# A change to a kernel

A Trainium2 kernel in Tile. Each change is traced through the code before it is run; then its result is given, and at the end why.

## The kernel

This version passes the check below. Parts that the changes do not touch are left out, as marked.

~~~python
from contextlib import ExitStack
from itertools import chain
import concourse.bass as bass
import concourse.tile as tile
from concourse import mybir
from concourse.bass import ds, ts
from concourse.masks import make_identity
from concourse._compat import with_exitstack
FP = mybir.dt.float32
BF = mybir.dt.bfloat16
F16 = mybir.dt.float16
I32 = mybir.dt.int32
U8 = mybir.dt.uint8
AF = mybir.ActivationFunctionType
ALU = mybir.AluOpType
AX = mybir.AxisListType
ET = mybir.EngineType
PSUM = bass.MemoryType.PSUM
DRAM = bass.MemoryType.DRAM
P = 128
D = 128
DE = 64
H = 8
EPS = 1e-5
SLOPE = 0.2
SUPER = 8
WIN = 42
QUAD = 4
LAG = 11
RING = 66
RROWS = 16
PEAKS = (3, 6)
SPARE = 2
OTHER = 960
STR = 5
DIG = 10
PIECE = 100
ROW = 2 * D + 1
MARK = 2048.0
MAGIC = float(3 << 22)
NGRP = 4
AHEAD_GRP = 6
NB = 4
FIRST = 2
AHEAD = 190
CHUNKS = (0.3, 0.271, 0.242, 0.187)
BECAUSE = "worked out within these bounds on the chip"
def _ceil(a, b):
    return -(-a // b)
def interleave(*jobs):
    jobs = [[g, max(n, 1), 0] for g, n in jobs]
    while jobs:
        job = min(jobs, key=lambda j: (j[2] + 0.5) / j[1])
        try:
            next(job[0])
            job[2] += 1
        except StopIteration:
            jobs.remove(job)
def some_steps(job, n):
    for _ in range(n):
        next(job, None)
        yield
class Later:
    def __init__(self):
        self.now = 0
        self.todo = {}
    def after(self, steps, job):
        self.todo.setdefault(self.now + steps, []).append(job)
    def step(self):
        self.now += 1
        for job in self.todo.pop(self.now, []):
            job()
    def rest(self):
        while self.todo:
            self.step()
            yield
@with_exitstack
def kernel_body(ctx: ExitStack, tc: tile.TileContext, n_edges, x, src, dst, ea, w_nv, w_qt, w_kt,
                    w_et, a1, a2, rows, cols, b2, out):
    nc = tc.nc
    NP = x.shape[0]
    NTN = NP // P
    NT = src.shape[1]
    NG = NT // SUPER
    NBIN = DIG * DIG
# ... lines 86 to 88 left out
    for i, share in enumerate(CHUNKS):
        n = NG - g0 if i == len(CHUNKS) - 1 else max(1, round(NG * share))
        mean = (min((g0 + n) * SUPER * P, n_edges) - g0 * SUPER * P) / NTN
        tiles = _ceil(int(mean + 3.75 * mean ** 0.5) + 1, P)
        chunks.append((g0, n, tiles, NTN * tiles))
        g0 += n
    NC = len(chunks)
    most_tiles = max(ct for _, _, ct, _ in chunks)
    blocks = []
    for c, (_, _, ct, _) in enumerate(chunks):
        for b in range(NTN):
            blocks.append((c, b, ct, _ceil(ct, QUAD), blocks[-1][4] + blocks[-1][3] if blocks else 0))
        assert 2 * QUAD >= ct > QUAD or 3 * QUAD >= ct > 2 * QUAD
    const = ctx.enter_context(tc.tile_pool(name="const", bufs=1))
    keep = ctx.enter_context(tc.tile_pool(name="keep", bufs=1))
    dram = ctx.enter_context(tc.tile_pool(name="dram", bufs=1, space=DRAM))
    hn_tab = dram.tile([NP, D], FP, name="hn_tab")
    q_tab = dram.tile([NP, 3 * D], BF, name="q_tab")
    kv_tab = dram.tile([NP, 6 * D], BF, name="kv_tab")
    off_d = dram.tile([NT, P], U8, name="off_d")
    pl_d = dram.tile([4 * most_tiles, P], U8, name="pl_d")
    qrow_d = dram.tile([P, NT], I32, name="qrow_d")
    flag_d = dram.tile([P, NT], FP, name="flag_d")
    hist_d = dram.tile([STR * DIG, STR * DIG], FP, name="hist_d")
    tabs = []
    for c in range(2):
        sizes = [t + min(n * SUPER, OTHER) for _, n, _, t in chunks[c::2]]
        assert chunks[c][3] >= max(t for _, _, _, t in chunks[c::2])
        tabs.append(dram.tile([max(sizes) * P, ROW], FP, name=f"tab{c}"))
    late = ctx.enter_context(tc.tile_pool(name="late", bufs=1))
    def clear_ends(c):
        ct = chunks[c][2]
        k = min(SPARE, ct)
        for b in range(NTN):
            nc.sync.dma_start(out=tabs[c % 2][(b * ct + ct - k) * P:(b + 1) * ct * P, :].rearrange("(p j) r -> p (j r)", p=P),
                             in_=blank[:, 0:k * ROW])
            yield
    ident = const.tile([P, P], FP, name="ident")
    make_identity(nc, ident)
    ident_b = const.tile([P, P], BF, name="ident_b")
    nc.vector.tensor_copy(ident_b, ident)
    minus_b = const.tile([P, P], BF, name="minus_b")
    nc.vector.tensor_scalar(minus_b, ident, -1.0, None, op0=ALU.mult)
    ones = const.tile([P, P], FP, name="ones")
    nc.vector.memset(ones, 1.0)
    scratch = ExitStack()
    once = scratch.enter_context(tc.tile_pool(name="once", bufs=1))
    first = once.tile([P, P], FP, name="first")
# ... lines 137 to 140 left out
    first_b = const.tile([P, P], F16, name="first_b")
    nc.vector.tensor_copy(first_b, first)
    rest_b = const.tile([P, P], F16, name="rest_b")
    nc.vector.tensor_sub(rest_b, ones, first)
    def iota(name, n, base, step, mult, kind=FP, p=P, pattern=None):
        i = once.tile([p, n], I32, name=name + "_i")
        nc.gpsimd.iota(i, pattern=pattern or [[step, n]], base=base, channel_multiplier=mult)
        f = const.tile([p, n], kind, name=name)
        nc.vector.tensor_copy(f, i)
        return f
    slot_of = [iota(f"slot_of{c}", ct, 0, 1, ct) for c, (_, _, ct, _) in enumerate(chunks)]
    filled = [late.tile([P, NTN], FP, name=f"filled{c}") for c in range(3)]
    iota_f = iota("iota_f", P, 1, 1, 0)
    bins_f = iota("bins_f", NBIN, 0, 1, 0)
    bins_b = const.tile([P, NBIN, STR], BF, name="bins_b")
# ... lines 156 to 158 left out
    third = const.tile([P, 1], FP, name="third")
# ... lines 160 to 164 left out
    a2_sb = const.tile([P, 32], FP, name="a2_sb")
    nc.vector.memset(a2_sb, 0.0)
    nc.scalar.dma_start(out=a2_sb[:, :H], in_=a2)
    b2_col = const.tile([P, 1], FP, name="b2_col")
    bend, line = (1.0 - SLOPE) / 2.0, (1.0 + SLOPE) / (1.0 - SLOPE)
    nc.vector.tensor_scalar(a2_sb, a2_sb, bend / H, None, op0=ALU.mult)
    nc.vector.tensor_reduce(a2_sb[:, H:H + 1], a2_sb[:, 0:H], AX.X, ALU.add)
    nc.vector.tensor_scalar(a2_sb[:, H:H + 1], a2_sb[:, H:H + 1], line, None, op0=ALU.mult)
    w_ea = const.tile([P, 2, D], FP, name="w_ea")
    cp = ctx.enter_context(tc.tile_pool(name="count", bufs=2))
    ip = ctx.enter_context(tc.tile_pool(name="plan", bufs=1))
    ps_c = ctx.enter_context(tc.tile_pool(name="ps_c", bufs=1, space=PSUM))
    ps_t = ctx.enter_context(tc.tile_pool(name="ps_t", bufs=1, space=PSUM))
    t_bank = ps_t.tile([P, 512], FP, name="t_bank")
    with tc.tile_pool(name="bias_row", bufs=1) as bp:
        b2_row = bp.tile([1, 4, 32], FP, name="b2_row")
        nc.vector.memset(b2_row, 0.0)
# ... lines 182 to 187 left out
        nc.vector.tensor_copy(b2_col, t_bank[:, 0:1])
    setup = ctx.enter_context(ExitStack())
    setup.enter_context(tc.manual_schedule(engines={ET.SP}))
    early = ExitStack()
    xp = early.enter_context(tc.tile_pool(name="index", bufs=1))
    raw_src = xp.tile([P, NT], I32, name="raw_src")
    nc.sync.dma_start(out=raw_src, in_=src)
    raw_dst = xp.tile([P, NT], I32, name="raw_dst")
    nc.sync.dma_start(out=raw_dst, in_=dst)
    nc.vector.memset(w_ea, 0.0)
    place1 = keep.tile([P, NT], BF, name="place1")
    block = keep.tile([P, NT], BF, name="block")
    base_i = keep.tile([1, NG], I32, name="base_i")
    trips = keep.tile([1, NC + 1], I32, name="trips")
    left = keep.tile([P, 1], FP, name="left")
    nc.vector.memset(left, 0.0)
    t_end = n_edges // P
    live = keep.tile([P, NT - t_end + 1], FP, name="live")
    slots = {}
    tps = early.enter_context(tc.tile_pool(name="off_ps", bufs=2, space=PSUM))
    def indices():
        f = xp.tile([P, NT], FP, name="f")
        nc.vector.tensor_copy(f, raw_src)
        whole = xp.tile([P, NT], FP, name="whole")
# ... lines 212 to 219 left out
        if t_end < NT:
            e_i = xp.tile([P, NT - t_end], I32, name="e_i")
            nc.gpsimd.iota(e_i, pattern=[[P, NT - t_end]], base=t_end * P, channel_multiplier=1)
            nc.vector.tensor_scalar(live[:, :NT - t_end], e_i, float(n_edges), None, op0=ALU.is_lt)
        offset = xp.tile([P, NT], FP, name="offset")
        nc.vector.tensor_copy(offset, raw_dst)
        head = xp.tile([1, NG], FP, name="head")
        bound_i = xp.tile([1, NG], I32, name="bound_i")
        nc.gpsimd.iota(bound_i, pattern=[[AHEAD, NG]], base=FIRST * NB * P - WIN, channel_multiplier=0)
        bound = xp.tile([1, NG], FP, name="bound")
        nc.vector.tensor_scalar(bound, bound_i, float(NP - WIN), None, op0=ALU.min)
# ... lines 231 to 236 left out
        inside = xp.tile([P, NT], FP, name="whole")
# ... lines 238 to 243 left out
        off_b = xp.tile([P, NT], BF, name="off_b")
        nc.vector.tensor_scalar(offset, offset, -1.0, float(WIN), op0=ALU.max, op1=ALU.min)
        nc.vector.tensor_scalar(off_b, offset, 1.0, None, op0=ALU.add)
        off_t = xp.tile([P, _ceil(NT, P), P], U8, name="off_t")
        for t0 in range(0, NT, 8 * P):
            m = min(8 * P, NT - t0)
            off_ps = tps.tile([P, 8, P], BF, name="tp")
# ... lines 251 to 265 left out
    x_c, hn_c, kv_c, q_c = (v.rearrange("(t p) d -> p t d", p=P) for v in (x, hn_tab, kv_tab, q_tab))
    win_loads = []
    start_of = {}
    def count(c):
        g0, n, _, _ = chunks[c]
        hist = ps_c.tile([P, 512], FP, name="run")
        opened = False
        wide = 5 * STR
        first_tile, last_tile = g0 * SUPER, (g0 + n) * SUPER
        for p0 in range(first_tile, last_tile, PIECE):
            w = min(PIECE, last_tile - p0)
            deep = ip.tile([P, PIECE], FP, name="deep")
            nc.vector.tensor_scalar(deep[:, :w], block[:, p0:p0 + w], 0.5, 1.0 / DIG, op0=ALU.add, op1=ALU.mult)
            nc.vector.tensor_scalar(deep[:, :w], deep[:, :w], -0.5, None, op0=ALU.add)
            nc.vector.tensor_scalar(deep[:, :w], deep[:, :w], MAGIC, None, op0=ALU.add)
            hi = cp.tile([P, PIECE], BF, name="hi")
            if w % STR:
                nc.vector.memset(hi, -1.0)
            nc.vector.tensor_scalar(hi[:, :w], deep[:, :w], -MAGIC, None, op0=ALU.add)
            lo = ip.tile([P, PIECE], BF, name="lo")
            if w % STR:
                nc.vector.memset(lo, -1.0)
            nc.vector.scalar_tensor_tensor(lo[:, :w], hi[:, :w], -float(DIG), block[:, p0:p0 + w],
                                           op0=ALU.mult, op1=ALU.add)
            for t0 in range(0, w, wide):
                groups = _ceil(min(wide, w - t0), STR)
                both = cp.tile([P, NBIN, STR], F16, name="one").rearrange("p a b -> p (a b)")
                two = []
                for i, v in enumerate((hi, lo)):
                    o = both[:, i * wide * DIG:(i + 1) * wide * DIG].rearrange("p (g b k) -> p g b k", b=DIG, k=STR)
                    nc.vector.tensor_tensor(
                        o[:, :groups], v[:, t0:t0 + groups * STR].rearrange("p (g k) -> p g k", k=STR).unsqueeze(2)
                        .to_broadcast([P, groups, DIG, STR]),
                        bins_b[:, :DIG, :].unsqueeze(1).to_broadcast([P, groups, DIG, STR]), op=ALU.is_equal)
                    two.append(o)
                yield
                for g in range(groups):
                    nc.tensor.matmul(hist[:STR * DIG, 0:STR * DIG], lhsT=two[0][:, g].rearrange("p b k -> p (b k)"),
                                     rhs=two[1][:, g].rearrange("p b k -> p k b"),
                                     start=not opened, stop=False, skip_group_check=True)
                    opened = True
        hist_sb = ip.tile([STR * DIG, STR * DIG], FP, name="hist_sb")
        nc.vector.tensor_copy(hist_sb, hist[:STR * DIG, :STR * DIG])
        nc.sync.dma_start(out=hist_d, in_=hist_sb)
        yield
    def plan(c):
        ct = chunks[c][2]
        whole = ip.tile([1, STR, NBIN], FP, name="whole_h")
        for s in range(STR):
            nc.sync.dma_start(out=whole[:, s, :].rearrange("p (a b) -> p a b", b=DIG),
                              in_=hist_d.rearrange("(a k) c -> a k c", k=STR)[:, s, s * DIG:(s + 1) * DIG].unsqueeze(0))
        yield
        start_of[c] = ip.tile([1, STR * NBIN], FP, name="start_of")
        so = start_of[c].rearrange("p (b s) -> p s b", s=STR)
        nc.vector.memset(so[:, 0, :], 0.0)
        for s in range(1, STR):
            nc.vector.tensor_add(so[:, s, :], so[:, s - 1, :], whole[:, s - 1, :])
        least = ip.tile([1, 2], FP, name="least")
        total = whole[:, STR - 1, :]
        nc.vector.tensor_add(total, so[:, STR - 1, :], whole[:, STR - 1, :])
        nc.vector.tensor_reduce(least[:, 1:2], total, AX.X, ALU.max)
        nc.vector.tensor_scalar(least[:, 1:2], least[:, 1:2], MARK, 1e6, op0=ALU.is_ge, op1=ALU.mult)
        nc.vector.tensor_scalar(start_of[c], start_of[c], least[:, 1:2], None, op0=ALU.add)
        nc.vector.tensor_scalar(total, total, least[:, 1:2], None, op0=ALU.subtract)
        if c < 2:
            nc.vector.tensor_reduce(least[:, 0:1], total[:, 0:NTN], AX.X, ALU.min)
            nc.vector.tensor_scalar(trips[:, c:c + 1], least[:, 0:1], float((ct - min(SPARE, ct)) * P), float(NTN),
                                    op0=ALU.is_lt, op1=ALU.mult)
        bank = ps_c.tile([P, 512], FP, name="run")
        nc.tensor.matmul(bank[:, 0:NTN], lhsT=ones[0:1, :], rhs=total[:, 0:NTN], start=True, stop=True)
        nc.vector.tensor_copy(filled[c % 3], bank[:, 0:NTN])
        yield
    def clear_rest(c):
        ct = chunks[c][2]
        rest = ct - min(SPARE, ct)
        if rest > 0:
            turns = nc.values_load(trips[0:1, c:c + 1], min_val=0, max_val=NTN, skip_runtime_bounds_check_because=BECAUSE)
            with tc.For_i(0, turns, 1) as b:
                for j in range(rest):
                    nc.sync.dma_start(out=tabs[c % 2][ds(b * (ct * P) + j * P, P), :], in_=blank[:, 0:ROW])
    def values(row, engine, high):
        return nc.values_load_multi_w_load_instructions(
            row, engines=[engine], min_val=0, max_val=high, skip_runtime_bounds_check_because=BECAUSE)[1]
    def place_slots(c):
        g0, n, ct, tiles = chunks[c]
        nt = n * SUPER
        batch = 8 * STR
        slots[c] = [late.tile([P, batch], I32, name=f"slots{c % 2}_{k}") for k in range(_ceil(nt, batch))]
        flags = {}
        first_none = max(0, t_end - g0 * SUPER)
        run = ps_c.tile([P, 512], FP, name="run")
# ... lines 357 to 360 left out
        def select(t0):
            m = min(STR, nt - t0)
            one = cp.tile([P, NBIN, STR], F16, name="one")
            nc.vector.tensor_tensor(
                one[:, :, :m], bins_b[:, :, :m],
                block[:, g0 * SUPER + t0:g0 * SUPER + t0 + m].unsqueeze(1).to_broadcast([P, NBIN, m]), op=ALU.is_equal)
            ones_of[t0] = one[:, :, :m]
        def add(t0, matrix):
            o = ones_of[t0]
            nc.tensor.matmul(strips[:, :, :o.shape[2]], lhsT=matrix, rhs=o, start=False, stop=False, skip_group_check=True)
        to_put = []
        def put_flags():
            for t0, t1, rank in to_put:
                nc.sync.dma_start(out=flag_d[:, g0 * SUPER + t0:g0 * SUPER + t1], in_=rank[:, :t1 - t0])
            to_put.clear()
        def settle(t0, t1):
# ... lines 377 to 380 left out
            rank = cp.tile([P, 8 * STR], FP, name="rank")
# ... lines 382 to 384 left out
            to = cp.tile([P, 8 * STR], FP, name="to")
# ... lines 386 to 392 left out
            some = cp.tile([P, 1], FP, name="some")
            nc.vector.tensor_reduce(some, rank[:, :m], AX.X, ALU.add)
            nc.vector.tensor_add(left, left, some)
            to_put.append((t0, t1, rank))
        select(0)
        for t0 in range(0, nt, STR):
# ... lines 399 to 404 left out
            if t0 == done:
                flags[t0] = cp.tile([P, batch], FP, name="num")
# ... lines 407 to 414 left out
        put_flags()
    def ready(c):
        yield from count(c)
        yield from plan(c)
        yield from place_slots(c)
    def ready_steps(c):
        nt = chunks[c][1] * SUPER
        return _ceil(nt, 5 * STR) + 4 + 2 * _ceil(nt, STR)
    def ready_enough():
        return ready_steps(0) - 2 * _ceil(chunks[0][1] * SUPER, STR) + 2 * 2 * 8 + 1
    def nodes():
        xts, hns, partss, parts2s, tpos, hTs, means, sqs, rs, mp = {}, {}, {}, {}, {}, {}, {}, {}, {}, {}
        size = {b: min(NB, NTN - b * NB) for b in range(_ceil(NTN, NB))}
        def load(b):
            n = size[b]
            xts[b] = np_.tile([P, NB, D], FP, name="xt")
            nc.sync.dma_start(out=xts[b][:, :n, :], in_=x_c[:, b * NB:b * NB + n, :])
        def centre(b):
            n, y = size[b], xts[b][:, :size[b], :]
            mean = np_.tile([P, NB], FP, name="mean_n")
            nc.vector.tensor_reduce(mean[:, :n], y, AX.X, ALU.add)
            nc.vector.tensor_scalar(mean[:, :n], mean[:, :n], 1.0 / D, None, op0=ALU.mult)
            nc.vector.tensor_sub(y, y, mean[:, :n].unsqueeze(2).to_broadcast([P, n, D]))
        def square(b):
            n = size[b]
            sqs[b] = np_.tile([P, NB, D], FP, name="sq_n")
            nc.scalar.activation(sqs[b][:, :n, :], xts[b][:, :n, :], AF.Square)
        def spread(b):
            n = size[b]
            var = np_.tile([P, NB], FP, name="var_n")
            nc.vector.tensor_reduce(var[:, :n], sqs.pop(b)[:, :n, :], AX.X, ALU.add)
            rs[b] = np_.tile([P, NB], FP, name="rstd_n")
            nc.vector.tensor_scalar(rs[b][:, :n], var[:, :n], 1.0 / D, EPS, op0=ALU.mult, op1=ALU.add)
        def root(b):
            nc.scalar.activation(rs[b][:, :size[b]], rs[b][:, :size[b]], AF.Sqrt)
        def scale(b):
            n, y = size[b], xts[b][:, :size[b], :]
            r = rs.pop(b)
            nc.vector.reciprocal(r[:, :n], r[:, :n])
            nc.vector.tensor_mul(y, y, r[:, :n].unsqueeze(2).to_broadcast([P, n, D]))
        def turn(b):
            tpos[b] = tps.tile([P, NB, P], FP, name="tp")
            xt = xts.pop(b)
            for j in range(size[b]):
                nc.tensor.transpose(tpos[b][:, j, :], xt[:, j, :], ident)
        def relu(b):
            n = size[b]
            hTs[b] = np_.tile([P, NB, P], FP, name="hT")
            nc.scalar.activation(hTs[b][:, :n, :], tpos.pop(b)[:, :n, :], AF.Relu)
            hns[b] = np_.tile([P, NB, D], FP, name="hn")
            partss[b] = np_.tile([P, NB, 3, D], BF, name="parts")
            parts2s[b] = np_.tile([P, NB, 3, 2 * D], BF, name="parts2")
        def project(b, j):
            mp[b, j] = mps.tile([P, 4, D], FP, name="mp")
            nc.tensor.matmul(mp[b, j].rearrange("p a d -> p (a d)"), lhsT=hTs[b][:, j, :],
                             rhs=w_all.rearrange("p a d -> p (a d)"), start=True, stop=False, skip_group_check=True)
        def biases(b, j):
            m = mp[b, j]
            nc.vector.tensor_add(m[:, 1:4:2, :], m[:, 1:4:2, :], bias_all[:, 1:4:2, :])
            nc.vector.tensor_add(hns[b][:, j, :], m[:, 0, :], bias_all[:, 0, :])
        def part(b, j, s):
            nc.scalar.activation(parts2s[b][:, j, s, :], mp[b, j][:, 2:4, :], AF.Copy)
            if s < 2:
                nc.vector.tensor_copy(partss[b][:, j, s, :], mp[b, j][:, 1, :])
            else:
                nc.scalar.activation(partss[b][:, j, s, :], mp[b, j][:, 1, :], AF.Copy)
        def take(b, j, s):
            nc.tensor.matmul(mp[b, j][:, 2:4, :], lhsT=minus_b, rhs=parts2s[b][:, j, s, :], start=False, stop=False,
                             skip_group_check=True)
            nc.tensor.matmul(mp[b, j][:, 1, :], lhsT=minus_b, rhs=partss[b][:, j, s, :], start=False, stop=s == 1,
                             skip_group_check=True)
        def store(b):
            t0, n = b * NB, size[b]
            i = nc.scalar.dma_start(out=kv_c[:, t0:t0 + n, :], in_=parts2s.pop(b)[:, :n].rearrange("p t s d -> p t (s d)"))
            for other in win_loads:
                tc.declare_no_dep(i.ins, other, reason="windows before lie in nodes that were done by then")
            nc.scalar.dma_start(out=hn_c[:, t0:t0 + n, :], in_=hns.pop(b)[:, :n, :])
            nc.scalar.dma_start(out=q_c[:, t0:t0 + n, :], in_=partss.pop(b)[:, :n].rearrange("p t s d -> p t (s d)"))
            stored[0] += n
        when = {}
        def at(t, order, job, *args):
            when.setdefault(t, []).append((order, len(when.get(t, ())), job, args))
        for b in size:
            t = 10 * b
            at(t - 22, 9, load, b)
            for k, job in enumerate((centre, square, spread, root, scale)):
                at(t - 8 + k, 8, job, b)
            at(t - 2, 0, turn, b)
            at(t - 1, 0, relu, b)
            for j in range(size[b]):
                u = t + 5 * (j // 2) + 2 * (j % 2)
                at(u, 3, project, b, j)
                at(u + 1, 3, biases, b, j)
                for s in range(3):
                    at(u + 2 + 2 * s, 4, part, b, j, s)
                    if s < 2:
                        at(u + 3 + 2 * s, 2, take, b, j, s)
            at(t + 15, 7, store, b)
        for t in range(min(when), max(when) + 1):
            for _, _, job, args in sorted(when.get(t, []), key=lambda j: j[:2]):
                job(*args)
            yield
    stored = [0]
    acc = ctx.enter_context(tc.tile_pool(name="acc", bufs=1)).tile([P, NTN, D], FP, name="acc")
    most = late.tile([P, 1], FP, name="most")
    sums = late.tile([P, 1], FP, name="sums")
    less_of = [late.tile([P, NTN], FP, name=f"less_of{c}") for c in range(2)]
    nothing = late.tile([P, 1], FP, name="nothing")
    nc.vector.memset(nothing, 1e30)
    sums_of = [late.tile([P, NTN], FP, name=f"sums_of{c}") for c in range(2)]
    def sum_chunk(c, most_in):
        less = less_of[c % 2]
        nc.scalar.activation(most_in, less, AF.Exp, bias=less[:, NTN - 1:NTN], scale=-1.0)
        if c > 0:
            fade = late.tile([P, 1], FP, name="fade_sums")
            nc.scalar.activation(fade, less_of[1 - c % 2][:, NTN - 1:NTN], AF.Exp, bias=less[:, NTN - 1:NTN], scale=-1.0)
        nc.vector.tensor_mul(sums_of[c % 2], sums_of[c % 2], most_in)
        part = late.tile([P, 1], FP, name="part_sums")
        nc.vector.tensor_reduce(part if c > 0 else sums, sums_of[c % 2], AX.X, ALU.add)
        if c > 0:
            nc.vector.scalar_tensor_tensor(sums, sums, fade, part, op0=ALU.mult, op1=ALU.add)
    def newest(top_of, old, new, pool):
        top = pool.tile([P, 1], FP, name="top")
        nc.vector.tensor_reduce(top, top_of, AX.X, ALU.max)
        nc.tensor.transpose(t_bank[0:1, 0:P], top, ident)
        top1 = pool.tile([1, 1], FP, name="top1")
        nc.vector.tensor_reduce(top1, t_bank[0:1, 0:P], AX.X, ALU.max)
        nc.tensor.matmul(t_bank[:, 0:1], lhsT=ones[0:1, :], rhs=top1, start=True, stop=True)
        shift = pool.tile([P, 2], FP, name="shift")
# ... lines 544 to 546 left out
        fade = pool.tile([P, 1], FP, name="fade")
        nc.scalar.activation(fade, shift[:, 1:2], AF.Exp, bias=shift[:, 0:1], scale=1.0)
        return fade, shift[:, 0:1]
    main = ctx.enter_context(ExitStack())
    rring = main.enter_context(tc.tile_pool(name="pr", bufs=1)).tile([P, RROWS, ROW], FP, name="row")
    p2 = main.enter_context(tc.tile_pool(name="p2", bufs=3))
    p1 = main.enter_context(tc.tile_pool(name="p1", bufs=2))
    ps_row = main.enter_context(tc.tile_pool(name="ps_row", bufs=2, space=PSUM))
    weights = setup.enter_context(tc.tile_pool(name="weights", bufs=1))
    blank = weights.tile([P, SPARE * ROW], FP, name="blank")
    nc.vector.memset(blank, 0.0)
    w_all = weights.tile([P, 4, D], FP, name="w_all")
    bias_all = weights.tile([P, 4, D], FP, name="bias_all")
    row_bc = weights.tile([P, 3, D], FP, name="row_bc")
    for i in range(3):
        nc.scalar.dma_start(out=row_bc[:, i, :], in_=rows[i:i + 1, :].to_broadcast([P, D]))
    with tc.tile_pool(name="prep", bufs=1) as prep, tc.tile_pool(name="prep_ps", bufs=1, space=PSUM) as pps:
        nc.sync.dma_start(out=w_all[:, 0, :], in_=w_nv[0])
        nc.sync.dma_start(out=w_all[:, 3, :], in_=w_nv[1])
        a1_sb = prep.tile([P, 3, D], FP, name="a1_sb")
        nc.sync.dma_start(out=a1_sb, in_=a1.rearrange("(s p) d -> p s d", p=P))
        wt = prep.tile([P, 3, D], FP, name="wt")
        for i, w in enumerate((w_qt, w_kt, w_et)):
            nc.sync.dma_start(out=wt[:, i, :], in_=w)
        col = prep.tile([P, 3], FP, name="col")
        nc.sync.dma_start(out=col, in_=cols)
        fold = pps.tile([P, 4, D], FP, name="fold")
# ... lines 574 to 578 left out
        colb = prep.tile([P, 3, P], FP, name="colb")
        for i in range(3):
            nc.vector.tensor_copy(colb[:, i, :], col[:, i:i + 1].to_broadcast([P, P]))
        bias_ps = pps.tile([P, D], FP, name="bias_ps")
# ... lines 583 to 588 left out
        mean = prep.tile([P, 4], FP, name="mean_w")
        for i, m in enumerate((w_all, bias_all)):
            nc.vector.tensor_reduce(mean[:, 2 * i:2 * i + 2], m[:, 0:4:3, :], AX.X, ALU.add)
            nc.vector.tensor_scalar(mean[:, 2 * i:2 * i + 2], mean[:, 2 * i:2 * i + 2], 1.0 / D, None, op0=ALU.mult)
            nc.vector.tensor_sub(m[:, 0:4:3, :], m[:, 0:4:3, :],
                                 mean[:, 2 * i:2 * i + 2].unsqueeze(2).to_broadcast([P, 2, D]))
    np_ = setup.enter_context(tc.tile_pool(name="nodes", bufs=2))
    tps = setup.enter_context(tc.tile_pool(name="t_ps", bufs=1, space=PSUM))
    mps = setup.enter_context(tc.tile_pool(name="m_ps", bufs=3, space=PSUM))
    node_steps = nodes()
    def nodes_for(g):
        while stored[0] * P < min(NP, FIRST * NB * P + AHEAD * g):
            next(node_steps)
    def first_nodes():
        while stored[0] < FIRST * NB and next(node_steps, 0) is None:
            yield
    first_ready = ready(0)
    clears = clear_ends(0)
    for _ in some_steps(clears, NTN // 2):
        pass
    interleave((some_steps(first_ready, ready_enough()), ready_enough()), (first_nodes(), 22 + 10 * FIRST + 5),
               (clears, NTN - NTN // 2))
    def scatter(c, g, k, row, sent):
        g0 = chunks[c][0]
        m = min(P, n_edges - (g * SUPER + k) * P)
        if m > 0:
            t = (g - g0) * SUPER + k
            i = nc.gpsimd.indirect_dma_start(
                out=tabs[c % 2][:, :], out_offset=bass.IndirectOffsetOnAxis(ap=slots[c][t // (8 * STR)][:m, t % (8 * STR):t % (8 * STR) + 1], axis=0),
                in_=row[:m, :], in_offset=None)
            for other in sent[-OTHER + 1:]:
                tc.declare_no_dep(i.ins, other, reason="every edge has a slot of its own")
            sent.append(i.ins)
    halves = SUPER // 2
    def first_stage(c):
        g0, n, _, _ = chunks[c]
# ... lines 625 to 629 left out
        def load(g):
            i = g - g0
            ea_g = p2.tile([P, halves * P], FP, name="ea_t")
# ... lines 633 to 635 left out
            kv = p2.tile([3 * WIN, 2 * D], BF, name="kv")
            nodes_for(g - g0 if c == 0 else NG)
            i = nc.sync.dma_start(out=kv, in_=win_v[ds(state["bases"][i % 8] * 3, 3 * WIN), :])
            win_loads.append(i.ins)
            offs = p2.tile([3 * WIN, SUPER * P], U8, name="offs")
            nc.sync.dma_start(out=offs, in_=off_d[g * SUPER:(g + 1) * SUPER, :].rearrange("t e -> (t e)").unsqueeze(0)
                              .to_broadcast([3 * WIN, SUPER * P]))
            got[g] = ea_g, kv, offs
        def select(g):
            ea_g, kv, offs = got[g]
            sel = p1.tile([3 * WIN, SUPER * P], BF, name="sel")
            nc.vector.tensor_scalar(sel, offs, third[:3 * WIN, :], None, op0=ALU.is_equal)
            got[g] = ea_g, kv, sel
        def evict(g, k, bank):
            at = ((g - g0) * halves + k) * 2 % RROWS
            row = rring[:, at:at + 2, :]
            if k % 2 == 0:
                nc.scalar.activation(rring[:, at:at + 4, 0:1].rearrange("p (k b) r -> p k (b r)", b=2),
                                     place1[:, g * SUPER:(g + 1) * SUPER].rearrange("p (b k) -> p k b", b=2)[:, k:k + 2, :],
                                     AF.Copy)
            nc.scalar.activation(row[:, :, 1:ROW], bank, AF.Copy)
            for b in range(2):
                scatter(c, g, b * halves + k, row[:, b, :], sent)
        load(g0)
        if n > 1:
            load(g0 + 1)
        select(g0)
        for g in range(g0, g0 + n):
            for k in range(halves):
                later.step()
                ea_g, kv, sel = got[g]
                bank = ps_row.tile([P, 2, 2 * D], FP, name="row_ps")
# ... lines 668 to 673 left out
                if k == 0 and g + 2 < g0 + n:
                    load(g + 2)
                if k == 1 and g + 1 < g0 + n:
                    select(g + 1)
                if c == 0:
                    next(node_steps, None)
                yield
        yield from later.rest()
    def second_stage():
        rows_of, qws, plss, state = {}, {}, {}, {}
        held = pb.tile([P, RING, ROW], FP, name="rows_of")
        state["s_ps"] = ps_s.tile([P, 512], FP, name="s_ps")
        nc.vector.memset(state["s_ps"], 0.0)
        def load(i):
            c, b, ct, _, _ = blocks[i]
            rows_of[i] = held[:, place_of[i]:place_of[i] + ct, :]
            nc.sync.dma_start(out=rows_of[i],
                              in_=tabs[c % 2][b * ct * P:(b + 1) * ct * P, :].rearrange("(p j) r -> p j r", p=P))
            qws[i] = ps.tile([P, 3 * D], BF, name="qw")
            nc.sync.dma_start(out=qws[i], in_=q_tab.rearrange("(p t) d -> t p d", p=P)[b])
        def places(i):
            ct = blocks[i][2]
            nc.tensor.transpose(t_bank[:ct, 0:P], rows_of[i][:, 0:ct, 0:1].rearrange("p j r -> p (j r)"), ident)
        def put_places(i):
            ct = blocks[i][2]
            plT = p3.tile([most_tiles, P], U8, name=f"plT{i % 2}")
            nc.scalar.activation(plT[:ct, :], t_bank[:ct, 0:P], AF.Copy)
            at = i % 4 * most_tiles
            nc.scalar.dma_start(out=pl_d[at:at + ct, :], in_=plT[:ct, :])
        def spread_places(i):
            ct = blocks[i][2]
            plss[i] = p1.tile([P, most_tiles * P], U8, name="pls")
            at = i % 4 * most_tiles
            nc.sync.dma_start(out=plss[i][:, 0:ct * P], in_=pl_d[at:at + ct, :].rearrange("t e -> (t e)").unsqueeze(0)
                              .to_broadcast([P, ct * P]))
        def select(i):
            n = blocks[i][2] * P
            sel = p1.tile([P, most_tiles * P], BF, name="sel_q")
            nc.vector.tensor_scalar(sel[:, 0:n], plss[i][:, 0:n], part1, None, op0=ALU.is_equal)
            plss[i] = sel
        def turn(i, q):
            m = min(QUAD, blocks[i][2] - q * QUAD)
            h_ps = ps_h.tile([P, QUAD * P], FP, name="h_ps")
            state[i, q] = h_ps
            for j in range(m):
                nc.tensor.matmul(h_ps[:, ts(j, P)], lhsT=rows_of[i][:, q * QUAD + j, 1:D + 1], rhs=ident,
                                 is_transpose=True, start=j == 0, stop=False, skip_group_check=True)
            for k in range(3):
                nc.tensor.matmul(h_ps[:, 0:m * P], lhsT=qws[i][:, ts(k, D)], rhs=plss[i][:, q * QUAD * P:(q * QUAD + m) * P],
                                 start=False, stop=k == 2, skip_group_check=True)
        def steep(i, q):
            m = min(QUAD, blocks[i][2] - q * QUAD)
            h_ps = state.pop((i, q))[:, 0:m * P]
            low = p3.tile([P, QUAD * P], FP, name="low")[:, 0:m * P]
            nc.scalar.activation(low, h_ps, AF.Copy, scale=SLOPE)
            nc.vector.tensor_max(rows_of[i][:, q * QUAD:q * QUAD + m, 1:D + 1],
                                 h_ps.rearrange("p (j e) -> p j e", j=m), low.rearrange("p (j e) -> p j e", j=m))
        def heads_of(i):
            ct = blocks[i][2]
            for r in range(4):
                nc.tensor.matmul(state["s_ps"][32 * r:32 * (r + 1), 0:ct * 32].rearrange("p (t e) -> p t e", t=ct), lhsT=a2_sb,
                                 rhs=rows_of[i][:, 0:ct, 1 + 32 * r:1 + 32 * (r + 1)], start=True, stop=True,
                                 skip_group_check=True)
        def add_bias(i):
            n = 32 * blocks[i][2]
            state["z"] = p3.tile([P, most_tiles * 32], FP, name="z")
            nc.scalar.activation(state["z"][:, 0:n], state["s_ps"][:, 0:n], AF.Identity, bias=b2_col)
        def by_slot(i):
            n = 32 * blocks[i][2]
            state["zt"] = p3.tile([P, most_tiles * 32], FP, name="zt")
            nc.vector.transpose(state["zt"][:, 0:n], state["z"][:, 0:n])
        def scores(i):
            c, b, ct, _, _ = blocks[i]
            none = ps.tile([P, most_tiles], FP, name="none")[:, 0:ct]
            nc.vector.tensor_scalar(none, slot_of[c], filled[c % 3][:, b:b + 1], -1e30, op0=ALU.is_ge, op1=ALU.mult)
            summed = ps.tile([P, most_tiles], FP, name="summed")[:, 0:ct]
            zt = state["zt"][:, 0:32 * ct].rearrange("p (t h) -> p t h", h=32)
            nc.vector.tensor_reduce(summed, zt[:, :, 0:H], AX.X, ALU.add, apply_absolute_value=True)
            nc.vector.tensor_add(none, none, zt[:, :, H])
            state["score", i] = score = ps.tile([P, most_tiles], FP, name="score")
            state["top"] = ps.tile([P, 1], FP, name="top_of")
            nc.vector.tensor_tensor_reduce(score[:, 0:ct], summed, none, 1.0, -3e38, op0=ALU.add, op1=ALU.max,
                                           accum_out=state["top"])
        def spread_top(i):
            nc.tensor.matmul(state["s_ps"][:, 0:P], lhsT=state["top"].to_broadcast([P, P]), rhs=ident, is_transpose=True,
                             start=True, stop=True, skip_group_check=True)
        def before(i):
            return less_of[blocks[i - 1][0] % 2][:, blocks[i - 1][1]:blocks[i - 1][1] + 1] if i > 0 else nothing
        def greatest(i):
            c, b, _, _, _ = blocks[i]
            nc.vector.tensor_scalar(state["s_ps"][:, 0:P], state["s_ps"][:, 0:P], -1.0, before(i), op0=ALU.mult, op1=ALU.min,
                                    accum_out=less_of[c % 2][:, b:b + 1])
        def exponentials(i):
            c, b, ct, _, _ = blocks[i]
            score = state["score", i][:, 0:ct]
            less = less_of[c % 2][:, b:b + 1]
            nc.scalar.activation(score, score, AF.Exp, bias=less, accum_out=sums_of[c % 2][:, b:b + 1])
            if c > 0:
                state["fade", i] = ps.tile([P, 1], FP, name="fade_of")
                nc.scalar.activation(state["fade", i], less_of[1 - c % 2][:, b:b + 1], AF.Exp, bias=less, scale=-1.0)
        def add_weights(c):
            sum_chunk(c, p3.tile([P, NTN], FP, name="most_in"))
        def weights(i, q):
            state["w", i, q] = ws = []
            for t in range(q * QUAD, min((q + 1) * QUAD, blocks[i][2])):
                w = pw.tile([P, P], FP, name="w")
                ws.append(w)
                if blocks[i][0] == NC - 1 and t in PEAKS:
                    state["peak", i, q] = w, t
                    continue
                nc.vector.tensor_scalar(w, iota_f, rows_of[i][:, t, 0:1], state["score", i][:, t:t + 1],
                                        op0=ALU.is_equal, op1=ALU.mult)
        def peaks(i, q):
            w, t = state.pop(("peak", i, q))
            nc.scalar.activation(w, iota_f, AF.Abs, bias=rows_of[i][:, t, 0:1], scale=-1.0)
            nc.scalar.activation(w, w, AF.Relu, bias=state["score", i][:, t:t + 1], scale=-4.0)
        def products(i, q):
            ct = blocks[i][2]
            if q == 0:
                state["o_ps"] = ps_o.tile([P, 512], FP, name="o_ps")
            for t, w in enumerate(state.pop(("w", i, q)), q * QUAD):
                nc.tensor.matmul(state["o_ps"][:, 0:D], lhsT=w, rhs=rows_of[i][:, t, D + 1:ROW], start=t == 0,
                                 stop=t == ct - 1)
        def add_sums(i):
            c, b, ct, _, _ = blocks[i]
            state.pop(("score", i))
            if c == 0:
                nc.vector.tensor_copy(acc[:, b, :], state["o_ps"][:, 0:D])
            else:
                nc.vector.scalar_tensor_tensor(acc[:, b, :], acc[:, b, :], state.pop(("fade", i)), state["o_ps"][:, 0:D],
                                               op0=ALU.mult, op1=ALU.add)
        plan_of = {}
        def at(when, turn_, job, *args):
            plan_of.setdefault(when, []).append((turn_, len(plan_of[when]) if when in plan_of else 0, job, args))
        for i, (c, b, ct, nq, i0) in enumerate(blocks):
            t = 2 * i0
            at(load_at(i), 2, load, i)
            first = t - 11
            at(first, 3, places, i)
            at(first + 1, 0, put_places, i)
            at(first + (5 if nq > 2 else 4), 0, spread_places, i)
            at(t - 1, 3, select, i)
            for q in range(nq):
# ... lines 817 to 840 left out
    for i, (_, _, ct, _, _) in enumerate(blocks):
        at = place_of[-1] + blocks[i - 1][2] if i else 0
        if at + ct > RING:
            at = 0
        place_of.append(at)
        free_at.append(max((2 * (blocks[j][4] + blocks[j][3] - 1) + LAG for j in owner_of[at:at + ct] if j is not None),
                           default=None))
        owner_of[at:at + ct] = [i] * ct
    def load_at(i):
        t = 2 * blocks[i][4] - (19 if blocks[i][3] > 2 else 17)
        return t if free_at[i] is None else max(t, free_at[i])
    def all_sums():
        less = less_of[(NC - 1) % 2]
        most_of = late.tile([P, NTN], FP, name="most_of")
        nc.vector.tensor_scalar(most, less[:, NTN - 1:NTN], -1.0, None, op0=ALU.mult)
        sum_chunk(NC - 1, most_of)
        return most_of
    def count_left():
        nc.tensor.matmul(t_bank[:, 0:1], lhsT=ones, rhs=left, start=True, stop=True)
        nc.vector.tensor_scalar(trips[:, NC:NC + 1], t_bank[0:1, 0:1], 0.0, float(NG), op0=ALU.is_gt, op1=ALU.mult)
    def other_edges(most_of):
        with tc.tile_pool(name="others", bufs=1) as op, tc.tile_pool(name="others_ps", bufs=1, space=PSUM) as ops_:
            turns = nc.values_load(trips[0:1, NC:NC + 1], min_val=0, max_val=NG, skip_runtime_bounds_check_because=BECAUSE)
            with tc.For_i(0, turns, 1) as g:
                b2_bc = op.tile([P, H], FP, name="b2_bc")
                nc.sync.dma_start(out=b2_bc, in_=b2.to_broadcast([P, H]))
                nc.vector.tensor_scalar(b2_bc, b2_bc, bend / H, None, op0=ALU.mult)
                ea_t = op.tile([P, halves * P], FP, name="ea_t")
                nc.sync.dma_start(out=ea_t, in_=ea.rearrange("g p f -> p g f")[:, ds(g, 1), :].rearrange("p a f -> p (a f)"))
                to = op.tile([P, SUPER], I32, name="to_n")
                nc.sync.dma_start(out=to, in_=dst[:, ds(g * SUPER, SUPER)])
                qrow = op.tile([P, SUPER], I32, name="qrow_n")
                nc.sync.dma_start(out=qrow, in_=qrow_d[:, ds(g * SUPER, SUPER)])
                flag = op.tile([P, SUPER], FP, name="flag")
                nc.sync.dma_start(out=flag, in_=flag_d[:, ds(g * SUPER, SUPER)])
                qf = op.tile([P, SUPER], FP, name="qf")
                nc.vector.tensor_copy(qf, qrow)
                blk = op.tile([P, SUPER], FP, name="blk")
# ... lines 879 to 882 left out
                pl = op.tile([P, SUPER], FP, name="pl")
                nc.vector.scalar_tensor_tensor(pl, blk, -float(P), qf, op0=ALU.mult, op1=ALU.add)
                row_f = op.tile([P, SUPER], FP, name="row_f")
# ... lines 886 to 888 left out
                z = op.tile([P, SUPER, H], FP, name="z_n")
                v = op.tile([P, SUPER, D], FP, name="v_n")
                for k in range(SUPER):
                    kv = op.tile([P, 6 * D], BF, name="kv_n")
                    nc.gpsimd.indirect_dma_start(out=kv, out_offset=None, in_=kv_tab[:, :],
                                                 in_offset=bass.IndirectOffsetOnAxis(ap=to[:, k:k + 1], axis=0))
                    qr = op.tile([P, 3 * D], BF, name="qr")
                    nc.gpsimd.indirect_dma_start(out=qr, out_offset=None, in_=q_tab[:, :],
                                                 in_offset=bass.IndirectOffsetOnAxis(ap=qrow[:, k:k + 1], axis=0))
                    whole = op.tile([P, 2 * D], FP, name="whole_n")
# ... lines 899 to 905 left out
                    bank = ops_.tile([P, 512], FP, name="bank")
# ... lines 907 to 909 left out
                    low = op.tile([P, D], FP, name="low_n")
                    nc.vector.tensor_scalar(low, hid, SLOPE, None, op0=ALU.mult)
                    nc.vector.tensor_max(hid, hid, low)
                    bank = ops_.tile([P, 512], FP, name="bank")
                    nc.tensor.transpose(bank[:, 0:P], hid, ident)
                    hT = op.tile([P, P], FP, name="hT_n")
                    nc.vector.tensor_copy(hT, bank[:, 0:P])
                    bank = ops_.tile([P, 512], FP, name="bank")
# ... lines 918 to 920 left out
                sc = op.tile([P, SUPER], FP, name="sc")
                nc.vector.tensor_reduce(sc, z, AX.X, ALU.add)
                nc.vector.tensor_scalar(sc, sc, 1.0 / bend, None, op0=ALU.mult)
                none = op.tile([P, SUPER], FP, name="none_n")
# ... lines 925 to 928 left out
                part = op.tile([P, 1], FP, name="part_n")
# ... lines 930 to 935 left out
                with tc.For_i(0, NTN, 1) as b:
                    here = op.tile([P, SUPER], FP, name="here")
                    nc.vector.tensor_tensor(here, blk, bins_f[:, ds(b, 1)].to_broadcast([P, SUPER]), op=ALU.is_equal)
                    bank = ops_.tile([P, 512], FP, name="bank")
                    for k in range(SUPER):
                        w = op.tile([P, P], FP, name="w_n")
# ... lines 942 to 946 left out
    ends = [load_at(c * NTN) for c in range(NC)]
    ends.append(2 * (blocks[-1][4] + blocks[-1][3]) + LAG)
    for c in range(NC + 1):
        jobs = []
        if c == NC:
            count_left()
        else:
            if c == 0:
                clear_rest(c)
            jobs.append((first_stage(c), chunks[c][1] * halves))
        if c > 0:
            n = ends[c] - ends[c - 1]
            jobs.append((some_steps(second, n), n))
        if c == 0:
            jobs.append((chain(first_ready, ready(1)), ready_steps(0) - ready_enough() + ready_steps(1)))
        elif c + 1 < NC:
            jobs.append((ready(c + 1), ready_steps(c + 1)))
        if c + 1 < 2:
            jobs.append((clear_ends(c + 1), NTN))
        if c == 0:
            with tc.manual_schedule(engines={ET.PE, ET.DVE, ET.Activation, ET.SP}):
                interleave(*jobs)
                for _ in node_steps:
                    pass
            clear_rest(1)
            setup.close()
            pb = main.enter_context(tc.tile_pool(name="pb", bufs=1))
            ps = main.enter_context(tc.tile_pool(name="ps", bufs=5))
            pw = main.enter_context(tc.tile_pool(name="pw", bufs=8))
            p3 = main.enter_context(tc.tile_pool(name="p3", bufs=1))
            ps_h = main.enter_context(tc.tile_pool(name="ps_h", bufs=2, space=PSUM))
            ps_s = main.enter_context(tc.tile_pool(name="ps_s", bufs=1, space=PSUM))
            ps_o = main.enter_context(tc.tile_pool(name="ps_o", bufs=1, space=PSUM))
        else:
            with tc.manual_schedule(engines={ET.PE, ET.DVE, ET.Activation, ET.SP}):
                interleave(*jobs)
    assert next(second, None) is None
    main.close()
    x_v, hn_v, out_v = (v.rearrange("(p t) d -> p t d", p=P) for v in (x, hn_tab, out))
    with tc.tile_pool(name="last", bufs=1, reuse_waits="tile") as lp:
        groups = [(t0, min(NGRP, NTN - t0)) for t0 in range(0, NTN, NGRP)]
        tiles = []
        affine = lp.tile([P, 2, D], FP, name="affine")
        def fetch(k):
            t0, n = groups[k]
            tiles.append([lp.tile([P, NGRP, D], FP, name=f"{v}{k}")[:, :n, :] for v in ("xt", "hn")])
            xt, hn = tiles[k]
            nc.sync.dma_start(out=hn, in_=hn_v[:, t0:t0 + n, :])
            nc.sync.dma_start(out=xt, in_=x_v[:, t0:t0 + n, :])
# ... lines 996 to 1005 left out
        rinv = lp.tile([P, 1], FP, name="rinv")
        nc.vector.reciprocal(rinv, t_bank[:, 0:1])
        nc.vector.tensor_scalar(part_of, part_of, rinv, None, op0=ALU.mult)
        var = lp.tile([P, NTN], FP, name="var")
        with tc.tile_pool(name="out_ps", bufs=5, space=PSUM) as ops_:
            for k, ((t0, n), (xt, hn)) in enumerate(zip(groups, tiles)):
# ... lines 1012 to 1015 left out
                bank = ops_.tile([P, NGRP, D], FP, name="out_ps")[:, :n, :]
# ... lines 1017 to 1032 left out
                if k % 3 == 2:
                    nc.vector.tensor_copy(xt, bank)
                else:
                    nc.scalar.activation(xt, bank, AF.Copy)
                nc.sync.dma_start(out=out_v[:, t0:t0 + n, :], in_=xt)
def kernel(x, src, dst, edge_attr_64, **weights):
    import numpy as np
    import concourse.bacc as bacc
    from concourse.bass_utils import run_bass_kernel_spmd
    w = {k.removeprefix("L0_gnn_"): np.asarray(v) for k, v in weights.items()}
    x, src, dst, ea = (np.asarray(v) for v in (x, src, dst, edge_attr_64))
# ... lines 1044 to 1046 left out
    def columns(v):
        return np.ascontiguousarray(np.pad(v, (0, edges - e)).reshape(edges // P, P).T)
    ea = np.pad(ea, ((0, edges - e), (0, 0))).reshape(edges // (SUPER * P), 2, SUPER * P // 2, DE)
    arrays = {
# ... lines 1051 to 1065 left out
    ins = [nc.dram_tensor(f"in_{k}", a.shape, mybir.dt.from_np(a.dtype), kind="ExternalInput").ap()
           for k, a in arrays.items()]
    out = nc.dram_tensor("out", (nodes, D), FP, kind="ExternalOutput").ap()
    with tile.TileContext(nc) as tc:
        kernel_body(tc, e, *ins, out)
    r = run_bass_kernel_spmd(nc, [{f"in_{k}": a for k, a in arrays.items()}], core_ids=[0])
    return r.results[0]["out"][:n]
~~~

## The check

Each version is built for the chip and then run in the instruction-level simulator with its race detector on. The run must end, and the outputs must be finite and agree with the reference within bounds. A version can fail by a data race, a semaphore race, a deadlock, NaN or inf, wrong values, a read of memory that it has not written, or a refusal by the build. The simulator fills memory that was never written with NaN and refuses most reads of bytes that still belong to an earlier tile. Tile gives a tile its slot at its first write; tiles of one tag take their slots in the order in which the code first writes them, while other ready work may be reordered; a deadlock over slots is found when the kernel is built.

## Change 1, to the kernel above

~~~diff
--- before.py
+++ after.py
@@ -1,5 +1,4 @@
 from contextlib import ExitStack
-from itertools import chain
 import concourse.bass as bass
 import concourse.tile as tile
 from concourse import mybir
@@ -42,7 +41,7 @@
 AHEAD_GRP = 6
 NB = 4
 FIRST = 2
-AHEAD = 190
+AHEAD = 140
 CHUNKS = (0.3, 0.271, 0.242, 0.187)
 BECAUSE = "worked out within these bounds on the chip"
 def _ceil(a, b):
@@ -171,9 +170,11 @@
     nc.vector.tensor_reduce(a2_sb[:, H:H + 1], a2_sb[:, 0:H], AX.X, ALU.add)
     nc.vector.tensor_scalar(a2_sb[:, H:H + 1], a2_sb[:, H:H + 1], line, None, op0=ALU.mult)
     w_ea = const.tile([P, 2, D], FP, name="w_ea")
-    cp = ctx.enter_context(tc.tile_pool(name="count", bufs=2))
-    ip = ctx.enter_context(tc.tile_pool(name="plan", bufs=1))
-    ps_c = ctx.enter_context(tc.tile_pool(name="ps_c", bufs=1, space=PSUM))
+    pools = [ctx.enter_context(tc.tile_pool(name="count", bufs=2)), ctx.enter_context(tc.tile_pool(name="plan", bufs=1)),
+             ctx.enter_context(tc.tile_pool(name="ps_c", bufs=1, space=PSUM))]
+    beside = []
+    def pools_of(c):
+        return beside if c == 1 else pools
     ps_t = ctx.enter_context(tc.tile_pool(name="ps_t", bufs=1, space=PSUM))
     t_bank = ps_t.tile([P, 512], FP, name="t_bank")
     with tc.tile_pool(name="bias_row", bufs=1) as bp:
@@ -268,6 +269,7 @@
     start_of = {}
     def count(c):
         g0, n, _, _ = chunks[c]
+        cp, ip, ps_c = pools_of(c)
         hist = ps_c.tile([P, 512], FP, name="run")
         opened = False
         wide = 5 * STR
@@ -310,6 +312,7 @@
         yield
     def plan(c):
         ct = chunks[c][2]
+        _, ip, ps_c = pools_of(c)
         whole = ip.tile([1, STR, NBIN], FP, name="whole_h")
         for s in range(STR):
             nc.sync.dma_start(out=whole[:, s, :].rearrange("p (a b) -> p a b", b=DIG),
@@ -348,6 +351,7 @@
             row, engines=[engine], min_val=0, max_val=high, skip_runtime_bounds_check_because=BECAUSE)[1]
     def place_slots(c):
         g0, n, ct, tiles = chunks[c]
+        cp, _, ps_c = pools_of(c)
         nt = n * SUPER
         batch = 8 * STR
         slots[c] = [late.tile([P, batch], I32, name=f"slots{c % 2}_{k}") for k in range(_ceil(nt, batch))]
@@ -495,21 +499,21 @@
         def at(t, order, job, *args):
             when.setdefault(t, []).append((order, len(when.get(t, ())), job, args))
         for b in size:
-            t = 10 * b
-            at(t - 22, 9, load, b)
+            t = 14 * b
+            at(t - 26, 9, load, b)
             for k, job in enumerate((centre, square, spread, root, scale)):
                 at(t - 8 + k, 8, job, b)
             at(t - 2, 0, turn, b)
             at(t - 1, 0, relu, b)
             for j in range(size[b]):
-                u = t + 5 * (j // 2) + 2 * (j % 2)
+                u = t + 7 * (j // 2) + 3 * (j % 2)
                 at(u, 3, project, b, j)
                 at(u + 1, 3, biases, b, j)
                 for s in range(3):
                     at(u + 2 + 2 * s, 4, part, b, j, s)
                     if s < 2:
                         at(u + 3 + 2 * s, 2, take, b, j, s)
-            at(t + 15, 7, store, b)
+            at(t + 18, 7, store, b)
         for t in range(min(when), max(when) + 1):
             for _, _, job, args in sorted(when.get(t, []), key=lambda j: j[:2]):
                 job(*args)
@@ -594,7 +598,9 @@
                                  mean[:, 2 * i:2 * i + 2].unsqueeze(2).to_broadcast([P, 2, D]))
     np_ = setup.enter_context(tc.tile_pool(name="nodes", bufs=2))
     tps = setup.enter_context(tc.tile_pool(name="t_ps", bufs=1, space=PSUM))
-    mps = setup.enter_context(tc.tile_pool(name="m_ps", bufs=3, space=PSUM))
+    mps = setup.enter_context(tc.tile_pool(name="m_ps", bufs=2, space=PSUM))
+    beside += [setup.enter_context(tc.tile_pool(name="count1", bufs=2)), setup.enter_context(tc.tile_pool(name="plan1", bufs=1)),
+               setup.enter_context(tc.tile_pool(name="ps_c1", bufs=1, space=PSUM))]
     node_steps = nodes()
     def nodes_for(g):
         while stored[0] * P < min(NP, FIRST * NB * P + AHEAD * g):
@@ -606,7 +612,7 @@
     clears = clear_ends(0)
     for _ in some_steps(clears, NTN // 2):
         pass
-    interleave((some_steps(first_ready, ready_enough()), ready_enough()), (first_nodes(), 22 + 10 * FIRST + 5),
+    interleave((some_steps(first_ready, ready_enough()), ready_enough()), (first_nodes(), 26 + 14 * FIRST + 5),
                (clears, NTN - NTN // 2))
     def scatter(c, g, k, row, sent):
         g0 = chunks[c][0]
@@ -958,7 +964,8 @@
             n = ends[c] - ends[c - 1]
             jobs.append((some_steps(second, n), n))
         if c == 0:
-            jobs.append((chain(first_ready, ready(1)), ready_steps(0) - ready_enough() + ready_steps(1)))
+            jobs.append((first_ready, (ready_steps(0) - ready_enough()) * 17 // 20))
+            jobs.append((ready(1), ready_steps(1)))
         elif c + 1 < NC:
             jobs.append((ready(c + 1), ready_steps(c + 1)))
         if c + 1 < 2:
~~~

### Trace

1. The diff in order, without judgement.
 - `chain` import removed. AHEAD goes from 190 to 140.
 - `cp`, `ip`, `ps_c` become the list `pools`; a second set `beside` is chosen by `pools_of(1)`.
 - `count`, `plan` and `place_slots` unpack their pools locally.
 - `nodes()`: pitch 14 instead of 10, load at t-26, u spacing 0/3/7/10, store at t+18.
 - `m_ps` goes from 3 to 2 buffers. `count1`, `plan1`, `ps_c1` are opened in `setup`.
 - First interleave weight becomes 26 + 14 * FIRST + 5.
 - The chained job becomes two: `first_ready` with weight `(ready_steps(0) - ready_enough()) * 17 // 20`, and `ready(1)` with `ready_steps(1)`.

2. Names. The only printed use of `chain` is the replaced line. `beside` gets its three pools before the body of `ready(1)` runs, since generators start at their first `next`. `plan` uses only `ip` and `ps_c` in its lines. Whether the hidden lines of `place_slots` use `ip` cannot be seen.

3. AHEAD. Both users change together: `bound_i` has step AHEAD from `FIRST * NB * P - WIN`, and `nodes_for` demands `FIRST * NB * P + AHEAD * g`. For g = 0 a window ends at or below 1024 and 8 tiles are stored; for g = 10 it ends at or below 2424, and `nodes_for` runs until stored*128 reaches that. Later `kv_c` stores lie above it, so `declare_no_dep` still names disjoint bytes.

4. `mp` with two buffers. An `mp` lives from u to u+6. For t = 0 that gives 0-6, 3-9, 7-13, 10-16, and the next block starts at 14 and 17. The slot freed at 6 is taken at 7, 9 at 10, 13 at 14, 16 at 17. No in-order engine needs a later instruction of its own to free a slot, so this place is sound.

5. Other node tiles. `xt` is loaded at t-26 and last read by `turn` at t-2; block b+2 loads at t+2. `t_ps` is filled at t-2 and read at t-1, with the next fill at t+12. `parts` is stored at t+18 and reused from t+30. The last part is at t+16, before the store. First nodes: steps -26 to 32 are 59, which is 26+28+5.

6. PSUM. During setup: ps_c 1, ps_t 1, ps_row 2, t_ps 1, m_ps 2, ps_c1 1, total 8 banks. The Trainium skill's PSUM page gives 8 banks of 2 KiB per partition, so it fits. `run` of chunk 0 and chunk 1 are in different banks, so neither `start` clears the other's accumulation.

7. SBUF. The added pools hold about 9 KiB. They are closed by `setup.close()` before `pb`, whose `rows_of` alone is 66*257*4 = 67,848 bytes. weights (about 8 KiB), nodes (about 35 KiB) and the new pools come to about 52 KiB, under what follows.

8. Shared DRAM and state. Does `hist_d` of chunk 1 overtake `plan(0)`? `ready_enough` covers count, plan and some of `place_slots(0)` before `ready(1)` exists, and Tile tracks `hist_d`. `slots0_k` and `slots1_k` have different tags. `left` is a read and write on the vector engine, tracked as well. `start_of[1]` ends its use in `place_slots(1)`, which `interleave` exhausts before `setup.close()`.

9. The split job. Does `place_slots(0)` stay ahead of the scatters? `scatter` reads `slots[c][t // (8 * STR)]`, a tile of 40 columns filled by `settle`. `interleave` picks the smallest `(j[2] + 0.5) / j[1]`, so a smaller weight makes a job slower, not faster. `first_stage(0)` has weight n*4 and uses 2 tiles per step.

10. Counting. Let c = ceil(nt/5). `ready_steps` budgets two yields per STR for `place_slots`, in all 2c; the yields themselves are in left-out lines, but `2 * 2 * 8 + 1` agrees with 16 yields per batch of 40 tiles. The count yields ceil(nt/25)+1 times and plan twice, so the first interleave leaves 34 place steps done: two batches, 80 tiles, and a little more.

11. The remainder declared to `interleave` was (2c-33) plus `ready_steps(1)`, all of it first spent on chunk 0. Now it is 0.85*(2c-33). When `first_stage(0)` ends its trips, about 34 + 1.7c - 28 = 1.7c + 6 of 2c steps have been taken. The deficit is 0.3c - 6, positive for nt above about 100.

12. Size of nt. NG is not printed. The block assert asks ct > 4 in the last chunk, about 430 edges per node block there, hence about 690 in chunk 0, so nt is at least 5.4*NTN. NBIN of 100 in two digits allows NTN near 80. As an illustration, nt = 752 with n = 94: c = 151, weight 269*17//20 = 228 over 376 trips, 0.61 steps or 1.5 tiles per trip, against 2 tiles used.
 - First trips: 80 tiles settled, 0 used.
 - Trip 100: about 237 processed, 200 settled, 200 used: level.
 - Trip 188: about 370 processed, 360 settled, 376 wanted.
 - Last trip: about 655 processed, 752 wanted.
 The old weight gave 573/376 = 1.52 steps, 3.8 tiles per trip, always ahead.

13. Consequence. From some middle trip the scatter is emitted before the `settle` that writes its `slots0_k` tile. Tile orders by the order of the code, so nothing makes that read wait for a later write; the offsets come from a tile not yet written. `first_stage` itself has no printed line that steps `first_ready`, and `later` cannot hold the rows long: `ps_row` has two banks and `rring` 16 rows.

14. Weighing. Nodes, banks, AHEAD and the second pool set all close. The weight with 17/20 slows the writer of `slots[0]` below its reader. That is certain on every schedule if `place_slots` yields as its budget says; the doubt is the hidden yields and NG. Forecast: a read of unwritten slot offsets by the indirect scatter.

Verdict before the run: it reads memory that it has not written, or goes out of bounds (chance of passing: 42 in 100).

### Result

The version read memory that it had not written, or went out of bounds.

~~~text
RuntimeError: Attempt to read data for sbuf tensor slots0_6_929 (id: 165) accessed memory that's uninitialized
~~~

## Trying a fix

Steps 9 to 13 found this: the reduced weight of `first_ready` lets `scatter` overtake `settle`. The message's `slots0_6` is chunk 0's seventh batch, tiles 240 to 279, first used at g = 30. The suffix 929 and id 165 only identify the tensor.

~~~diff
--- before.py
+++ after.py
@@ -965,5 +965,5 @@
             jobs.append((some_steps(second, n), n))
         if c == 0:
-            jobs.append((first_ready, (ready_steps(0) - ready_enough()) * 17 // 20))
+            jobs.append((first_ready, ready_steps(0)))
             jobs.append((ready(1), ready_steps(1)))
         elif c + 1 < NC:
~~~

With n groups, `first_stage(0)` uses 40 tiles in 20 trips. The new weight gives `first_ready` about 0.88 steps per trip, or 17.6 steps against the likely 16 per batch, so its initial lead grows; the undiminished remainder would still fall short of 16. Pools and separate jobs stay. The risks are the left-out yields of `place_slots` and a race between the two preparations, hidden so far. The margin makes passing likely. Chance of passing: 84 in 100.

The patched version passed the check.

The run confirms that, paced by `ready_steps(0)`, `settle` keeps ahead of `scatter` in this check; the patched version was not run on a chip. That cures the emission order by pacing alone, with no added dependency. The 16 steps per batch rest on left-out lines. The two preparations still run as separate jobs; given up is only the smaller share for `first_ready`. The printed lines show no second place to mend.

## Why change 1 failed

Tile works out dependencies from the accesses in the order in which the code traces them, so the scatter's read of the offsets cannot wait for a `settle` that comes later in the code.

Before the change these lines were protected only by the pace: `first_ready` was chained ahead of `ready(1)` in one job, and its steps drew on the larger weight of the two together.

On a chip (not run), the scatter would use stale offsets and place rows wrongly, so it would be harmed too.

The trace in hindsight. The deciding steps are 9 and 11 to 13, and they hold: step 9 read the direction of the weight, and the others followed it to the failure.

The recount agrees. 269*17//20 is 228, 228/376 is 0.61, and 573/376 is 1.52.

Steps 10 and 11 rested on the left-out yields of `place_slots`, and step 12 on a guessed nt of 752. With those numbers batch 5, counted from 0, would narrowly pass: it needs 96 steps and has 96. The message names batch 6, which fits these numbers and a larger nt as well. At nt = 1000 batch 5 has about 96.2 of 96 steps, and batch 6 about 109 of 112.

The failure and the pass of the patched version agree with the pacing account, but they settle neither the exact yields nor NG. The trace named no second fault, and the patched version showed none.

To carry over. When the weight or the grouping of a producer job in an interleave like this one changes, compare its units per step with the consumer's over the whole run, including the head start and the batch size, because Tile does not make a read wait for a write emitted later.
